# A change to a kernel

A Trainium2 kernel in raw Bass. Each change is traced through the code before it is run; then its result is given, and at the end why.

## The inputs

From the reference program:

~~~python
kernel_name = 'mk_adaln_d1_jaxref_r4_0bc225'
~~~

The reference program's inputs, by name, type and shape:

~~~text
L0_attn_x: float32 [8, 2048, 256]
L0_attn_w_qkv: float32 [256, 1536]
L0_attn_b_qkv: float32 [1536]
L0_attn_w_fc: float32 [512, 256]
L0_attn_b_fc: float32 [256]
L0_attn_gamma: float32 [256]
L0_attn_beta: float32 [256]
L0_ffn_W_r: float32 [256, 256]
L0_ffn_W_k: float32 [256, 256]
L0_ffn_W_v: float32 [256, 256]
L0_ffn_mu_r: float32 [256]
L0_ffn_mu_k: float32 [256]
L0_c: float32 [8, 256]
L0_wmod: float32 [256, 1536]
~~~

## The kernel

This version passes the check below. Parts that the changes do not touch are left out, as marked.

~~~python
from contextlib import ExitStack
import concourse.bass as bass
from concourse import mybir
F32 = mybir.dt.float32
F32R = mybir.dt.float32r
ALU = mybir.AluOpType
ACT = mybir.ActivationFunctionType
AX = mybir.AxisListType.X
P = 128
def adaln_block(nc, x, w_qkv, b_qkv, w_fc, b_fc, gamma, beta, w_r, w_k, w_v, mu_r, mu_k, c, wmod, out):
    B, L, D = x.shape
    HD = w_fc.shape[0]
    DX = 64
    H = HD // DX
    KD = D // P
    NP = H // 2
    CT = 512
    CH = L // CT
    NT = CT // P
    LAST = D - 1
    QK = 2 * HD
    SM_SCALE = float(DX) ** -0.5
    EPS_LN, EPS_ATT = 1e-5, 1e-6
    assert (KD, NP, NT, CH) == (2, 4, 4, 4)
    x_v = x.rearrange("b (j t p) d -> b j p t d", p=P, t=NT)
    out_v = out.rearrange("b (j t p) d -> b j p t d", p=P, t=NT)
    with ExitStack() as ctx:
        def sb(name, shape):
            return ctx.enter_context(nc.sbuf_tensor(name, shape, F32))
        def part(name, shape):
            return ctx.enter_context(nc.sbuf_tensor(name, shape, F32R))
        def bank(name):
            return ctx.enter_context(nc.psum_tensor(name, [P, 512], F32))
        def sem(name):
            return ctx.enter_context(nc.semaphore(name))
        gram = bank("gram")
        tr = [bank(f"tr{h}") for h in range(KD)]
        att = [bank(f"att{q}") for q in range(2)]
        work = [bank(f"work{w}") for w in range(3)]
        def r_banks(alone):
            return (att[0], att[1]) if alone else (work[2], work[0])
        def k_banks(alone):
            return (gram, work[2]) if alone else (work[1], work[2])
        def att_banks(j, alone):
            return tr if alone and j == 1 else att
        ident = sb("ident", [P, P])
        ident_c = sb("ident_c", [P, KD, D])
        last_c = sb("last_c", [P, D])
        neg_half, half, quarter, minus_one, eps_att = (
            sb(n, [P, NT]) for n in ("neg_half", "half", "quarter", "minus_one", "eps_att"))
        wqkv_sb = sb("wqkv_sb", [P, KD, 3 * HD])
        wqk_last = sb("wqk_last", [P, QK])
        bv_col = sb("bv_col", [P, NP])
        wfc_c = sb("wfc_c", [P, NP, D])
        w_r_t = sb("w_r_t", [P, KD, D])
        w_k_t = sb("w_k_t", [P, KD, D])
        w_v_t = sb("w_v_t", [P, KD, D])
        mu_col = sb("mu_col", [P, 2, KD])
        wv_t = sb("wv_t", [P, NP, D])
        th_c = sb("th_c", [P, KD * B])
        silu_u = sb("silu_u", [P, KD * B])
        silu = sb("silu", [P, KD * B])
        mod_col = sb("mod_col", [P, 8, B])
        vb_col = sb("vb_col", [P, NP, B])
        col8 = sb("col8", [B, 2])
        fc_mean = sb("fc_mean", [P, NP])
        scratch = nc.dram_tensor("row_scratch", [B, 5 * D + QK], F32)
        rows = sb("rows", [P, 4, D])
        g_row = sb("g_row", [P, D])
        mod_now = sb("mod_now", [P, 4])
        wvf_hi = part("wvf_hi", [P, KD, D])
        wvf_lo = part("wvf_lo", [P, KD, D])
        d_now = sb("d_now", [P, KD])
        neg_d = sb("neg_d", [P, 1])
        wqk_aug = sb("wqk_aug", [P, KD, QK])
        wv_aug = sb("wv_aug", [P, NP, D])
        res = sb("res", [P, KD, D])
        g_sb = sb("g_sb", [P, KD, D])
        gq = sb("gq", [P, KD, HD])
        s_max = sb("s_max", [P, NP])
        s_dif = sb("s_dif", [P, NP, DX])
        s_exp = sb("s_exp", [P, NP, DX])
        s_sum = sb("s_sum", [P, NP])
        s_inv = sb("s_inv", [P, NP])
        attn = sb("attn", [P, NP, P])
        m_sb = sb("m_sb", [P, KD, D])
        x_in = sb("x_in", [P, CH, NT, D])
        z = sb("z", [P, 2, NT, D])
        z_t = sb("z_t", [P, CH, KD, CT])
        st_a = sb("st_a", [P, CH, NT, 6])
        ag_a = sb("ag_a", [P, CH, 8, NT])
        ssq = sb("ssq", [P, 2, NT])
        sq = sb("sq", [P, NT, D])
        ve_o = sb("ve_o", [P, 2, NT])
        rs_o = sb("rs_o", [P, 2, NT])
        t_buf = sb("t_buf", [P, NT, D])
        x2 = sb("x2", [P, CH, NT, D])
        st_2 = sb("st_2", [P, 2, NT, 6])
        ag_2 = sb("ag_2", [P, 2, 8, NT])
        z2 = sb("z2", [P, NT, D])
        h2t = sb("h2t", [P, KD, 1 + L])
        mx = sb("mx", [P, 2, 2, KD, CT])
        xr, xk = mx[:, 0], mx[:, 1]
        k_hi, k_lo = (part(n, [P, 2, KD, CT]) for n in ("k_hi", "k_lo"))
        y = sb("y", [P, 2, NT, D])
        dif = t_buf[:].rearrange("p t d -> p (t d)").rearrange("p (k n) -> p k n", k=KD)
        pv_t = gq[:].rearrange("p m (n d) -> p (m n) d", d=D)
        def y_buf(j, alone):
            return x_in[:, j] if alone else y[:, j % 2]
        def k_split(j):
            return k_hi[:, j % 2], k_lo[:, j % 2]
        def o_banks(j, alone):
            return att if alone and j == CH - 1 else work[0:2]
        def mixed(j, alone):
            return (z_t[:, 2 * j - CH], z_t[:, 2 * j - CH + 1]) if alone and j >= CH // 2 else (xr[:, j % 2], xk[:, j % 2])
        wmod_sb = h2t[:, :, 1:1 + 6 * D]
        w_ffn = y[:].rearrange("p s t d -> p (s t d)")[:, 0:3 * KD * D].rearrange(
            "p (n k d) -> p n k d", n=3, k=KD)
        NR = 5 * D + QK
        CB, CA, QB, GB = 0, D, 2 * D, 2 * D + QK
        room8 = mx[0:B].rearrange("p m s k n -> p (m s k n)")
        row8 = room8[:, 0:NR]
        tmp8 = room8[:, NR:NR + 4 * D].rearrange("p (n d) -> p n d", n=4)
        bqk8 = z2[0:B].rearrange("p t d -> p (t d)")
        c_sb, gamma8, beta8, bfc8 = (t_buf[0:B, n] for n in range(4))
        ident_ready = sem("ident_ready")
        const_ready = sem("const_ready")
        pool_step = sem("pool_step")
        c_loaded = sem("c_loaded")
# ... lines 130 to 174 left out
        score_done = sem("score_done")
        sm_step = sem("sm_step")
        s_dif_ready = sem("s_dif_ready")
        exp_done = sem("exp_done")
        attn_ready = sem("attn_ready")
        pv_done = sem("pv_done")
        pv_ready = sem("pv_ready")
        m_done = sem("m_done")
        m_ready = sem("m_ready")
        x_loaded = [sem(f"x_loaded{j}") for j in range(CH)]
        st_a_done = sem("st_a_done")
        ag_a_step = sem("ag_a_step")
        rs_a_ready = sem("rs_a_ready")
        z_ready = sem("z_ready")
        z_turned = sem("z_turned")
        z_used = sem("z_used")
        z_t_ready = sem("z_t_ready")
        x2_rowed = [sem(f"x2_rowed{j}") for j in range(CH)]
        x2_filled = [sem(f"x2_filled{j}") for j in range(CH)]
        att_done = sem("att_done")
        ssq_ready = sem("ssq_ready")
        ve_o_done = sem("ve_o_done")
        rs_o_ready = sem("rs_o_ready")
        t_done = sem("t_done")
        x2_ready = sem("x2_ready")
        st_2_done = sem("st_2_done")
        ag_2_step = sem("ag_2_step")
        rs_2_step = sem("rs_2_step")
        rs_2_ready = sem("rs_2_ready")
        z2_ready = sem("z2_ready")
        z2_turned = sem("z2_turned")
        h2_ready = sem("h2_ready")
        dif_done = sem("dif_done")
        xk_mixed = sem("xk_mixed")
        xr_mixed = sem("xr_mixed")
        k_done = sem("k_done")
        k_pos_ready = sem("k_pos_ready")
        k_sq_ready = sem("k_sq_ready")
        k_hi_ready = sem("k_hi_ready")
        k_lo_ready = sem("k_lo_ready")
        r_done = sem("r_done")
        th_ready = sem("th_ready")
        o_done = sem("o_done")
        ro_ready = sem("ro_ready")
        x2_stored = [sem(f"x2_stored{j}") for j in range(CH)]
        y_end_stored = sem("y_end_stored")
        y_end_ready = sem("y_end_ready")
        y_stored = [sem(f"y_stored{s}") for s in range(2)]
        def wait_past(eng, semaphore, count):
            if not isinstance(count, int) or count > 0:
                eng.wait_ge(semaphore, count)
        block = ctx.enter_context(nc.Block())
        @block.sync
        def _(sp):
            def load_x(b, j):
                sp.dma_start(x_in[:, j], x_v[b, j]).then_inc(x_loaded[j], 16)
            def load_ca_row(b):
                src = scratch[b, CA:CA + D].partition_broadcast(P)
                sp.dma_start(rows[:, 3], src).then_inc(ca_loaded, 16)
            def load_edges(b):
                sp.dma_start(wqk_aug[P - 1:P, KD - 1, :], scratch[b, QB:QB + QK].unsqueeze(0)).then_inc(edge_loaded, 16)
                sp.dma_start(res[P - 1:P, KD - 1, :], scratch[b, CB:CB + D].unsqueeze(0)).then_inc(edge_loaded, 16)
            def load_gates(b):
                src = scratch[b, GB:GB + 2 * D].partition_broadcast(P)
                sp.dma_start(rows[:, 0:2].rearrange("p r d -> p (r d)"), src).then_inc(gates_loaded, 16)
            def load_gb(b):
                src = scratch[b, GB + 2 * D:NR].partition_broadcast(P)
                sp.dma_start(rows[:, 2], src).then_inc(gb_loaded, 16)
            def next_x(b, j):
                sp.wait_ge(z_ready, CH * (b - 1) + j + 1)
                load_x(b, j)
            def next_ca(b):
                sp.wait_ge(m_ready, b)
                sp.wait_ge(wv_ready, b)
                load_ca_row(b)
                load_edges(b)
            def next_gates(b):
                for j in range(CH):
                    sp.wait_ge(x2_rowed[j], 16 * b)
                sp.wait_ge(now_step, 3 * b - 2)
                load_gates(b)
            def next_gb(b):
                sp.wait_ge(now_ready, b)
                load_gb(b)
            def store_x2(b, j):
                sp.wait_ge(x2_ready, CH * b + j + 1)
                sp.dma_start(out_v[b, j], x2[:, j]).then_inc(x2_stored[j], 16)
            def row_x2(b, j):
                sp.dma_start(x2[:, j], rows[:, 1].unsqueeze(1).to_broadcast([P, NT, D])).then_inc(x2_rowed[j], 16)
            def renew_x2(b, j):
                sp.wait_ge(gates_loaded, 16 * (b + 1))
                sp.wait_ge(x2_stored[j], 16 * b)
                sp.wait_ge(z2_ready, CH * (b - 1) + j + 1)
                row_x2(b, j)
            def row_steps(b, far):
                next_gates(b + 1)
                if far:
                    next_x(b + 2, 0)
                    next_x(b + 2, 1)
                store_x2(b, 0)
                renew_x2(b + 1, 0)
                if far:
                    next_x(b + 2, 2)
                store_x2(b, 1)
                renew_x2(b + 1, 1)
                next_gb(b + 1)
                if far:
                    next_x(b + 2, 3)
                store_x2(b, 2)
                renew_x2(b + 1, 2)
                store_x2(b, 3)
                renew_x2(b + 1, 3)
                if far:
                    next_ca(b + 2)
# ... lines 289 to 316 left out
            row_steps(0, True)
            with sp.Fori(1, B - 2) as b:
                row_steps(b, True)
            row_steps(B - 2, False)
            for j in range(CH - 1):
                store_x2(B - 1, j)
            for q in range(2):
                half = slice(2 * q, 2 * q + 2)
                sp.wait_ge(y_end_ready, q + 1)
                sp.dma_start(out_v[B - 1, CH - 1, :, half], y_buf(CH - 1, True)[:, half]).then_inc(y_end_stored, 16)
            sp.wait_ge(y_stored[0], 16 * B * CH // 2)
            sp.wait_ge(y_stored[1], 16 * (B * CH // 2 - 1))
            sp.wait_ge(y_end_stored, 32)
        @block.gpsimd
        def _(pool):
            def build_constants():
                nc.gpsimd.memset(ident[:], 0.0).then_inc(pool_step, 1)
                nc.gpsimd.memset(ident_c[:], -1.0 / D).then_inc(pool_step, 1)
                nc.gpsimd.memset(last_c[:], -1.0 / D).then_inc(pool_step, 1)
                pool.wait_ge(pool_step, 3)
                nc.gpsimd.affine_select(out=ident[:], in_=ident[:], compare_op=ALU.not_equal, fill=1.0, base=0,
                                        pattern=[[-1, P]], channel_multiplier=1).then_inc(ident_ready, 1)
                nc.gpsimd.affine_select(out=ident_c[:], in_=ident_c[:], compare_op=ALU.not_equal, fill=1.0 - 1.0 / D,
                                        base=0, pattern=[[P, KD], [-1, D]], channel_multiplier=1).then_inc(const_ready, 1)
                nc.gpsimd.memset(last_c[:, LAST:D], 1.0 - 1.0 / D).then_inc(const_ready, 1)
                nc.gpsimd.memset(half[:], 0.5).then_inc(const_ready, 1)
                nc.gpsimd.memset(minus_one[:], -1.0).then_inc(const_ready, 1)
                nc.gpsimd.memset(quarter[:], 0.25).then_inc(const_ready, 1)
                nc.gpsimd.memset(eps_att[:], EPS_ATT).then_inc(const_ready, 1)
                nc.gpsimd.memset(neg_half[:], -0.5).then_inc(const_ready, 1)
                nc.gpsimd.memset(attn[:], 0.0).then_inc(const_ready, 1)
                nc.gpsimd.memset(h2t[:, :, 0:1], 0.0).then_inc(const_ready, 1)
                nc.gpsimd.memset(z[:, :, :, LAST:D], 1.0).then_inc(const_ready, 1)
                pool.wait_ge(const_ready, 10)
            def layernorm_factors(i, st, ag, st_done, ag_step, ready, eps):
                pool.wait_ge(st_done, i + 1)
                nc.gpsimd.tensor_tensor(ag[:, 0], st[:, :, 1], st[:, :, 4], ALU.add)
                nc.gpsimd.tensor_tensor(ag[:, 1], st[:, :, 1], st[:, :, 4], ALU.subtract)
                nc.gpsimd.tensor_tensor(ag[:, 2], st[:, :, 2], st[:, :, 5], ALU.add).then_inc(ag_step, 1)
                pool.wait_ge(ag_step, 4 * i + 1)
                nc.gpsimd.tensor_tensor(ag[:, 3], ag[:, 0], half[:], ALU.mult)
                nc.gpsimd.tensor_tensor(ag[:, 4], ag[:, 1], ag[:, 1], ALU.mult)
                nc.gpsimd.tensor_scalar(ag[:, 5], ag[:, 2], 1.0 / D, eps, ALU.mult, ALU.add).then_inc(ag_step, 1)
                pool.wait_ge(ag_step, 4 * i + 2)
                nc.gpsimd.tensor_tensor(ag[:, 4], ag[:, 4], quarter[:], ALU.mult).then_inc(ag_step, 1)
                pool.wait_ge(ag_step, 4 * i + 3)
                nc.gpsimd.tensor_tensor(ag[:, 6], ag[:, 4], ag[:, 5], ALU.add).then_inc(ag_step, 1)
                pool.wait_ge(ag_step, 4 * i + 4)
                nc.gpsimd.tensor_tensor(ag[:, 7], ag[:, 6], neg_half[:], ALU.pow).then_inc(ready, 1)
            def rstd_a(b, j):
                layernorm_factors(CH * b + j, st_a[:, j], ag_a[:, j], st_a_done, ag_a_step, rs_a_ready, EPS_LN)
            def rstd_2(b, j):
                i, ag = CH * b + j, ag_2[:, j % 2]
                layernorm_factors(i, st_2[:, j % 2], ag, st_2_done, ag_2_step, rs_2_step, EPS_LN)
                nc.gpsimd.tensor_tensor(ag[:, 0], ag[:, 3], minus_one[:], ALU.mult).then_inc(rs_2_step, 1)
                pool.wait_ge(rs_2_step, 2 * i + 2)
                nc.gpsimd.tensor_tensor(ag[:, 1], ag[:, 0], ag[:, 7], ALU.mult).then_inc(rs_2_ready, 1)
            def rstd_o(b, j):
                i, s = CH * b + j, j % 2
                pool.wait_ge(ssq_ready, i + 1)
                nc.gpsimd.tensor_tensor(ve_o[:, s], ssq[:, s], eps_att[:], ALU.add).then_inc(ve_o_done, 1)
                pool.wait_ge(ve_o_done, i + 1)
                nc.gpsimd.tensor_tensor(rs_o[:, s], ve_o[:, s], neg_half[:], ALU.pow).then_inc(rs_o_ready, 1)
            def fill_x2(b, j):
                pool.wait_ge(x2_rowed[j], 16 * (b + 1))
                nc.gpsimd.dma_start(x2[:, j], x_v[b, j], accum_op=ALU.add).then_inc(x2_filled[j], 16)
            def prep_wv(b):
                centre_wv(b)
                bias_wv(b)
            def centre_wv(b):
                pool.wait_ge(ca_loaded, 16 * (b + 1))
                wait_past(pool, m_ready, b)
                nc.gpsimd.tensor_tensor(wv_aug[:], wv_t[:], rows[:, 3].unsqueeze(1).to_broadcast([P, NP, D]),
                                        ALU.mult).then_inc(wv_step, 1)
                pool.wait_ge(wv_step, 2 * b + 1)
                nc.gpsimd.tensor_tensor(wv_aug[:, :, 0:LAST], wv_aug[:, :, 0:LAST],
                                        wv_aug[:, :, LAST:D].to_broadcast([P, NP, LAST]), ALU.subtract).then_inc(wv_step, 1)
            def bias_wv(b):
                pool.wait_ge(wv_step, 2 * b + 2)
                pool.wait_ge(vb_ready, 1)
                nc.gpsimd.tensor_copy(wv_aug[:, :, LAST], vb_col[:, :, b]).then_inc(wv_ready, 1)
            def add_y(b, j, alone=False):
                i = CH * b + j
                pool.wait_ge(ro_ready, 2 * i + 2)
                pool.wait_ge(x2_stored[j], 16 * (b + 1))
                nc.gpsimd.dma_start(out_v[b, j], y_buf(j, alone), accum_op=ALU.add).then_inc(y_stored[j % 2], 16)
            def row_steps(b, first, far):
                n = b + 1
                rstd_o(b, 0)
                if not first:
                    add_y(b - 1, 2)
                    fill_x2(b, 2)
                rstd_2(b, 0)
                if first:
                    rstd_o(b, 1)
                    rstd_a(n, 2)
                    rstd_2(b, 1)
                    rstd_o(b, 2)
                    rstd_a(n, 3)
                else:
                    prep_wv(n)
                    rstd_o(b, 1)
                    rstd_2(b, 1)
                    rstd_o(b, 2)
                    add_y(b - 1, 3)
                    fill_x2(b, 3)
                rstd_2(b, 2)
                rstd_o(b, 3)
                if first:
                    prep_wv(n)
                add_y(b, 0)
                fill_x2(n, 0)
                rstd_2(b, 3)
                if far:
                    rstd_a(n + 1, 0)
                    rstd_a(n + 1, 1)
                add_y(b, 1)
                fill_x2(n, 1)
                if far:
                    rstd_a(n + 1, 2)
                    rstd_a(n + 1, 3)
            def last_row(b):
                rstd_o(b, 0)
# ... lines 440 to 454 left out
            for j in range(CH):
                rstd_a(0, j)
            pool.wait_ge(w_copied, 2)
            pool.wait_ge(row8_b_ready, 1)
            centre_wv(0)
            rstd_a(1, 0)
            rstd_a(1, 1)
            bias_wv(0)
            for j in range(CH):
                fill_x2(0, j)
            row_steps(0, True, True)
            with pool.Fori(1, B - 2) as b:
                row_steps(b, False, True)
            row_steps(B - 2, False, False)
            last_row(B - 1)
        @block.scalar
        def _(act):
            def load_weights():
                act.dma_start(bqk8, b_qkv[0:QK].partition_broadcast(B)).then_inc(bias_loaded, 16)
                act.dma_start(bfc8, b_fc.partition_broadcast(B)).then_inc(bias_loaded, 16)
# ... lines 475 to 486 left out
            def tanh_c():
                act.wait_ge(c_turned, 1)
                nc.scalar.activation(th_c[:], work[0][:, 0:KD * B], ACT.Tanh, scale=0.5).then_inc(c_tanh, 1)
            def copy_weights(first, dsts):
                for n, (dst, src) in enumerate(dsts):
                    act.wait_ge(w_turned, first + n + 1)
                    nc.scalar.activation(dst.rearrange("p a d -> p (a d)"), src[:], ACT.Copy).then_inc(w_copied, 1)
            def copy_z_t(b, j):
                i = CH * b + j
                for h in range(KD):
                    act.wait_ge(z_turned, 2 * i + h + 1)
                    nc.scalar.activation(z_t[:, j, h], tr[h][:], ACT.Copy).then_inc(z_t_ready, 1)
            def copy_gram(b):
                act.wait_ge(z_used, CH * (b + 1))
                nc.scalar.activation(g_sb[:, 0], gram[:, 0:D], ACT.Copy)
                nc.scalar.activation(g_sb[:, 1, P:D], gram[:, D:D + P], ACT.Copy).then_inc(g_up_ready, 1)
            def copy_gram_low(b):
                act.wait_ge(gram_turned, b + 1)
                nc.scalar.activation(g_sb[:, 1, 0:P], gram[:, D + P:2 * D], ACT.Copy).then_inc(g_ready, 1)
            def copy_gq(b):
                for m in range(KD):
                    act.wait_ge(gq_done, 2 * b + m + 1)
                    nc.scalar.activation(gq[:, m], att[m][:], ACT.Copy).then_inc(gq_ready, 1)
            def exps(b):
                act.wait_ge(s_dif_ready, b + 1)
                nc.scalar.activation(s_exp[:], s_dif[:], ACT.Exp, scale=SM_SCALE).then_inc(exp_done, 1)
            def copy_pv(b):
                for g in range(2):
                    act.wait_ge(pv_done, 2 * b + g + 1)
                    nc.scalar.activation(pv_t[:, 2 * g:2 * g + 2].rearrange("p n d -> p (n d)"), att[g][:],
                                         ACT.Copy).then_inc(pv_ready, 1)
            def squares(b, j, alone=False):
                i, s = CH * b + j, j % 2
                wait_past(act, ssq_ready, i)
                for t in range(NT):
                    if t % 2 == 0:
                        act.wait_ge(att_done, 2 * i + t // 2 + 1)
                    ins = nc.scalar.activation(sq[:, t], att_banks(j, alone)[t // 2][:, (t % 2) * D:(t % 2 + 1) * D], ACT.Square,
                                               scale=float(D) ** -0.5, accum_out=ssq[:, s, t:t + 1])
                ins.then_inc(ssq_ready, 1)
            def copy_h2(b, j):
                i = CH * b + j
                for h in range(KD):
                    act.wait_ge(z2_turned, 2 * i + h + 1)
                    nc.scalar.activation(h2t[:, h, 1 + j * CT:1 + (j + 1) * CT], tr[h][:], ACT.Identity,
                                         bias=mod_now[:, h:h + 1], scale=mod_now[:, 2 + h:3 + h]).then_inc(h2_ready, 1)
            def take_r(b, j, alone=False):
                i, y_j = CH * b + j, y_buf(j, alone)
                if not alone:
                    wait_past(act, y_stored[j % 2], 16 * (2 * b + j // 2))
                for q in range(2):
                    act.wait_ge(r_done, 2 * i + q + 1)
                    nc.scalar.activation(y_j[:, 2 * q:2 * q + 2].rearrange("p t d -> p (t d)"), r_banks(alone)[q][:],
                                         ACT.Tanh, scale=0.5).then_inc(th_ready, 1)
            def take_k(b, j, alone=False, halves=(0, 1)):
                i = CH * b + j
                for h in halves:
                    k = k_banks(alone)[h]
                    act.wait_ge(k_done, 2 * i + h + 1)
                    nc.scalar.activation(k[:], k[:], ACT.Relu).then_inc(k_pos_ready, 1)
                    act.wait_ge(k_pos_ready, 2 * i + h + 1)
                    nc.scalar.activation(k[:], k[:], ACT.Square).then_inc(k_sq_ready, 1)
                    act.wait_ge(k_sq_ready, 2 * i + h + 1)
                    nc.scalar.activation(k_split(j)[0][:, h], k[:], ACT.Copy).then_inc(k_hi_ready, 1)
            def prep_base_qk(b):
                act.wait_ge(prep_step, 2 * b + 2)
                for k in range(KD):
                    n = P if k < KD - 1 else P - 1
                    nc.scalar.activation(wqk_aug[0:n, k], wqk_last[0:n], ACT.Copy, scale=neg_d[0:n])
                    ins = nc.scalar.activation(res[0:n, k], ident_c[0:n, k], ACT.Copy, scale=d_now[0:n, k:k + 1])
                ins.then_inc(prep_base, 1)
            def make_z2(b, j):
                i, s = CH * b + j, j % 2
                act.wait_ge(rs_2_ready, i + 1)
                for t in range(NT):
                    ins = nc.scalar.activation(z2[:, t], x2[:, j, t], ACT.Identity, bias=ag_2[:, s, 1, t:t + 1],
                                               scale=ag_2[:, s, 7, t:t + 1])
                ins.then_inc(z2_ready, 1)
            def row_steps(b, first):
                n = b + 1
                squares(b, 0)
                copy_z_t(n, 0)
                prep_base_qk(n)
                if first:
                    squares(b, 1)
                    copy_z_t(n, 1)
                    make_z2(b, 0)
                else:
                    take_r(b - 1, 3)
                    take_k(b - 1, 3)
                    make_z2(b, 0)
                    squares(b, 1)
                    copy_z_t(n, 1)
                copy_h2(b, 0)
                squares(b, 2)
                copy_z_t(n, 2)
                take_r(b, 0)
                make_z2(b, 1)
                take_k(b, 0)
                copy_h2(b, 1)
                squares(b, 3)
                make_z2(b, 2)
                copy_z_t(n, 3)
                copy_gram(n)
                copy_gram_low(n)
                copy_h2(b, 2)
                take_r(b, 1)
                take_k(b, 1)
                copy_gq(n)
                make_z2(b, 3)
                exps(n)
                take_r(b, 2)
                take_k(b, 2, halves=(0,))
                copy_pv(n)
                take_k(b, 2, halves=(1,))
                copy_h2(b, 3)
# ... lines 603 to 647 left out
        def _(dve):
            def make_silu():
                dve.wait_ge(c_tanh, 1)
                nc.vector.scalar_tensor_tensor(silu_u[:], th_c[:], 1.0, work[0][:, 0:KD * B], ALU.add,
                                               ALU.mult).then_inc(row8_step, 1)
                dve.wait_ge(row8_step, 1)
                nc.vector.tensor_scalar(silu[:], silu_u[:], 0.5, None, ALU.mult).then_inc(silu_ready, 1)
            def take_mod_col(half, done, bank):
                dve.wait_ge(done, 1)
                flat = mod_col[:].rearrange("p m b -> p (m b)")
                w = KD * B
                for m, add in ((2 * half, 0.0), (2 * half + 1, 1.0)):
                    ins = nc.vector.tensor_scalar(flat[:, m * w:(m + 1) * w], bank[:, m * w:(m + 1) * w], add, None, ALU.add)
                ins.then_inc(mod_col_ready, 1)
            def rows_a():
                centred = row8[:, CB:CB + D]
                dve.wait_ge(rows_a_done, 1)
                dve.wait_ge(bias_loaded, 16 * 2)
                nc.vector.tensor_scalar(row8[:, CA:CA + D], work[0][0:B, D:2 * D], 1.0, None, ALU.add)
                nc.vector.scalar_tensor_tensor(centred, work[0][0:B, 0:D], 0.0, bfc8, ALU.add, ALU.add,
                                               accum_out=col8[:, 0:1]).then_inc(row8_a_read, 1)
                dve.wait_ge(row8_a_read, 1)
                nc.vector.tensor_scalar(col8[:, 1:2], col8[:, 0:1], 1.0 / D, None, ALU.mult).then_inc(row8_step, 1)
                dve.wait_ge(row8_step, 2)
                nc.vector.tensor_scalar(centred, centred, col8[:, 1:2], None,
                                        ALU.subtract).then_inc(row8_ca_ready, 1)
            def rows_bias():
                dve.wait_ge(bias_done, 1)
                for g in range(2):
                    ins = nc.vector.tensor_tensor(row8[:, QB + g * HD:QB + (g + 1) * HD], work[1 + g][0:B, :],
                                                  bqk8[:, g * HD:(g + 1) * HD], ALU.add)
                ins.then_inc(row8_a_ready, 1)
            def take_vb():
                dve.wait_ge(vb_done, 1)
                dve.wait_ge(small_loaded, 16 * 5)
                for p in range(NP):
                    ins = nc.vector.tensor_scalar(vb_col[:, p], work[1][:, p * B:(p + 1) * B], bv_col[:, p:p + 1], None, ALU.add)
                ins.then_inc(vb_ready, 1)
            def rows_b():
# ... lines 687 to 689 left out
                for n in range(2):
                    src, size, sign = work[0][0:B, n * D:(n + 1) * D], tmp8[:, 2 * n], tmp8[:, 2 * n + 1]
                    nc.vector.tensor_scalar(sign, src, -1.0, None, ALU.mult).then_inc(row8_step, 1)
                    dve.wait_ge(row8_step, steps + 1)
                    nc.vector.tensor_tensor(size, sign, src, ALU.max).then_inc(row8_step, 1)
                    dve.wait_ge(row8_step, steps + 2)
                    nc.vector.tensor_scalar(sign, src, 0.0, 2.0, ALU.is_ge, ALU.mult).then_inc(row8_step, 1)
                    nc.vector.tensor_scalar(size, size, 0.25, None, ALU.max).then_inc(row8_step, 1)
                    dve.wait_ge(row8_step, steps + 4)
                    nc.vector.scalar_tensor_tensor(size, sign, -1.0, size, ALU.add, ALU.mult).then_inc(row8_step, 1)
                    dve.wait_ge(row8_step, steps + 5)
                    steps += 5
                nc.vector.tensor_tensor(row8[:, GB:GB + D], tmp8[:, 0], gamma8, ALU.mult)
                nc.vector.tensor_tensor(row8[:, GB + D:GB + 2 * D], tmp8[:, 0], beta8, ALU.mult)
                nc.vector.tensor_scalar(row8[:, GB + 2 * D:NR], tmp8[:, 2], 0.5, None, ALU.mult).then_inc(row8_b_ready, 1)
            def centre_fc():
                dve.wait_ge(wfc_loaded, 16)
                nc.vector.tensor_reduce(fc_mean[:], wfc_c[:], AX, ALU.add).then_inc(fc_step, 1)
                dve.wait_ge(fc_step, 1)
                nc.vector.tensor_scalar(fc_mean[:], fc_mean[:], 1.0 / D, None, ALU.mult).then_inc(fc_step, 1)
                dve.wait_ge(fc_step, 2)
                for p in range(NP):
                    ins = nc.vector.tensor_scalar(wfc_c[:, p], wfc_c[:, p], fc_mean[:, p:p + 1], None, ALU.subtract)
                ins.then_inc(fc_ready, 1)
            def stats_a(b, j):
                i = CH * b + j
                dve.wait_ge(x_loaded[j], 16 * (b + 1))
                for t in range(NT):
                    ins = nc.vector.bn_stats(st_a[:, j, t], x_in[:, j, t])
                ins.then_inc(st_a_done, 1)
            def make_z(b, j, first=False):
                i = CH * b + j
                dve.wait_ge(rs_a_ready, i + 1)
                if not (first and j < 2):
                    dve.wait_ge(z_used, i - 1)
                for t in range(NT):
                    ins = nc.vector.tensor_scalar(z[:, j % 2, t, 0:LAST], x_in[:, j, t, 0:LAST], ag_a[:, j, 3, t:t + 1],
                                                  ag_a[:, j, 7, t:t + 1], ALU.subtract, ALU.mult)
                ins.then_inc(z_ready, 1)
            def make_x2(b, j, mixes=None, alone=False):
                i, s = CH * b + j, j % 2
                wait_past(dve, xk_mixed, CH * b + (max(j - 1, 0) if mixes is None else mixes))
                dve.wait_ge(rs_o_ready, i + 1)
                for t in range(NT):
                    ins = nc.vector.scalar_tensor_tensor(t_buf[:, t], att_banks(j, alone)[t // 2][:, (t % 2) * D:(t % 2 + 1) * D],
                                                         rs_o[:, s, t:t + 1], g_row[:], ALU.mult, ALU.mult)
                ins.then_inc(t_done, 1)
                dve.wait_ge(t_done, i + 1)
                dve.wait_ge(x2_filled[j], 16 * (b + 1))
                nc.vector.tensor_tensor(x2[:, j], t_buf[:], x2[:, j], ALU.add).then_inc(x2_ready, 1)
            def stats_2(b, j):
                i, s = CH * b + j, j % 2
                dve.wait_ge(x2_ready, i + 1)
                for t in range(NT):
                    ins = nc.vector.bn_stats(st_2[:, s, t], x2[:, j, t])
                ins.then_inc(st_2_done, 1)
            def mix(b, j, made=None, alone=False):
                i = CH * b + j
                if not alone:
                    wait_past(dve, r_done, 2 * i - 2)
                    wait_past(dve, k_done, 2 * i - 2)
                wait_past(dve, xk_mixed, i)
                dve.wait_ge(x2_ready, CH * b + (min(j + 2, CH) if made is None else made))
                dve.wait_ge(h2_ready, 2 * i + 2)
                prev = h2t[:, :, j * CT:(j + 1) * CT]
                nc.vector.tensor_tensor(dif, h2t[:, :, 1 + j * CT:1 + (j + 1) * CT], prev, ALU.subtract).then_inc(dif_done, 1)
                dve.wait_ge(dif_done, i + 1)
                for n, (dst, ready) in enumerate(zip(mixed(j, alone), (xr_mixed, xk_mixed))):
                    for h in range(KD):
                        ins = nc.vector.scalar_tensor_tensor(dst[:, h], dif[:, h], mu_col[:, n, h:h + 1], prev[:, h],
                                                             ALU.mult, ALU.add)
                    ins.then_inc(ready, 1)
            def low_k(b, j, alone=False):
                i = CH * b + j
                for h in range(KD):
                    dve.wait_ge(k_hi_ready, 2 * i + h + 1)
                    hi, lo = k_split(j)
                    nc.vector.tensor_tensor(lo[:, h], k_banks(alone)[h][:], hi[:, h].bitcast(F32), ALU.subtract).then_inc(k_lo_ready, 1)
            def gate_o(b, j, alone=False, add=False):
                i, y_j = CH * b + j, y_buf(j, alone)
                dve.wait_ge(th_ready, 2 * i + 2)
                for q in range(2):
                    dve.wait_ge(o_done, 2 * i + q + 1)
                    half = y_j[:, 2 * q:2 * q + 2].rearrange("p t d -> p (t d)")
                    nc.vector.scalar_tensor_tensor(half, half, 1.0, o_banks(j, alone)[q][:], ALU.add, ALU.mult).then_inc(ro_ready, 1)
                    if add:
                        dve.wait_ge(ro_ready, 2 * i + q + 1)
                        nc.vector.tensor_tensor(half, half, x2[:, j, 2 * q:2 * q + 2].rearrange("p t d -> p (t d)"),
                                                ALU.add).then_inc(y_end_ready, 1)
            def take_g(b):
                dve.wait_ge(gates_loaded, 16 * (b + 1))
                nc.vector.tensor_copy(g_row[:], rows[:, 0])
                nc.vector.tensor_copy(mod_now[:], mod_col[:, 4:8, b]).then_inc(now_step, 1)
                dve.wait_ge(now_step, 3 * b + 1)
            def take_wvf(b, alone=False):
# ... lines 785 to 789 left out
                nc.vector.tensor_tensor(wvf, w_v_t[:], rows[:, 2].unsqueeze(1).to_broadcast([P, KD, D]),
                                        ALU.mult).then_inc(now_step, 1)
                dve.wait_ge(now_step, 3 * b + 2)
                nc.vector.tensor_copy(wvf_hi[:], wvf).then_inc(now_step, 1)
# ... lines 794 to 796 left out
            def prep_now(b):
                dve.wait_ge(ca_loaded, 16 * (b + 1))
                nc.vector.tensor_scalar(neg_d[:], rows[:, 3, LAST:D], -1.0, None, ALU.mult).then_inc(prep_step, 1)
                nc.vector.tensor_copy(d_now[:], mod_col[:, 2:4, b]).then_inc(prep_step, 1)
            def prep_qk(b):
                dve.wait_ge(prep_base, b + 1)
                for k in range(KD):
                    n = P if k < KD - 1 else P - 1
                    nc.vector.scalar_tensor_tensor(wqk_aug[0:n, k], wqkv_sb[0:n, k, 0:QK], d_now[0:n, k:k + 1],
                                                   wqk_aug[0:n, k], ALU.mult, ALU.add)
                    ins = nc.vector.scalar_tensor_tensor(res[0:n, k], last_c[0:n], neg_d[0:n], res[0:n, k],
                                                         ALU.mult, ALU.add)
                ins.then_inc(qk_ready, 1)
            def softmax_dif(b):
# ... lines 811 to 822 left out
            def softmax_norm(b):
                dve.wait_ge(exp_done, b + 1)
                nc.vector.tensor_reduce(s_sum[:], s_exp[:], AX, ALU.add).then_inc(sm_step, 1)
                dve.wait_ge(sm_step, 4 * b + 3)
                nc.vector.reciprocal(s_inv[:], s_sum[:]).then_inc(sm_step, 1)
                dve.wait_ge(sm_step, 4 * b + 4)
                for g in range(2):
                    lo = g * DX
                    ins = nc.vector.tensor_tensor(attn[lo:lo + DX, :, lo:lo + DX], s_exp[lo:lo + DX],
                                                  s_inv[lo:lo + DX].unsqueeze(2).to_broadcast([DX, NP, DX]), ALU.mult)
                ins.then_inc(attn_ready, 1)
            def make_m(b):
                dve.wait_ge(m_done, b + 1)
                dve.wait_ge(edge_loaded, 32 * (b + 1))
                nc.vector.tensor_tensor(m_sb[:].rearrange("p k d -> p (k d)"), gram[:],
                                        res[:].rearrange("p k d -> p (k d)"), ALU.add).then_inc(m_ready, 1)
            def row_steps(b, first, far):
                n = b + 1
                take_g(b)
                prep_now(n)
                make_x2(b, 0)
                stats_2(b, 0)
                if first:
                    stats_a(n, 2)
                    stats_a(n, 3)
                    make_x2(b, 1)
                    stats_2(b, 1)
                    make_z(n, 2)
                else:
                    prep_qk(n)
                    low_k(b - 1, 3)
                    make_z(n, 2)
                    make_x2(b, 1)
                    stats_2(b, 1)
                mix(b, 0)
                if first:
                    prep_qk(n)
                else:
                    gate_o(b - 1, 3)
                take_wvf(b)
                make_x2(b, 2)
                stats_2(b, 2)
                low_k(b, 0)
                make_z(n, 3)
                mix(b, 1)
                gate_o(b, 0)
                make_x2(b, 3)
                mix(b, 2)
                low_k(b, 1)
                stats_2(b, 3)
                if far:
                    stats_a(n + 1, 0)
                gate_o(b, 1)
                softmax_dif(n)
                if far:
                    stats_a(n + 1, 1)
                softmax_norm(n)
                if far:
                    make_z(n + 1, 0)
                    make_z(n + 1, 1)
                    stats_a(n + 1, 2)
                low_k(b, 2)
                make_m(n)
                mix(b, 3)
                if far:
                    stats_a(n + 1, 3)
                gate_o(b, 2)
            def last_row(b):
                take_g(b)
                make_x2(b, 0)
                stats_2(b, 0)
                make_x2(b, 1, mixes=0, alone=True)
                stats_2(b, 1)
                low_k(b - 1, 3)
                make_x2(b, 2, mixes=0, alone=True)
                mix(b, 0, made=3)
                gate_o(b - 1, 3)
                stats_2(b, 2)
                mix(b, 1, made=3)
                make_x2(b, 3, mixes=2, alone=True)
                take_wvf(b, alone=True)
                low_k(b, 0)
                stats_2(b, 3)
                mix(b, 2, alone=True)
                gate_o(b, 0)
                low_k(b, 1, alone=True)
                mix(b, 3, alone=True)
                gate_o(b, 1, alone=True)
                low_k(b, 2, alone=True)
                low_k(b, 3, alone=True)
                gate_o(b, 2, alone=True)
                gate_o(b, 3, alone=True, add=True)
            make_silu()
            stats_a(0, 0)
            stats_a(0, 1)
            rows_a()
            dve.wait_ge(const_ready, 10)
            make_z(0, 0, first=True)
            take_mod_col(0, mod_a_done, att[0])
            stats_a(0, 2)
            make_z(0, 1, first=True)
            stats_a(0, 3)
            make_z(0, 2, first=True)
            rows_bias()
            prep_now(0)
            make_z(0, 3, first=True)
            dve.wait_ge(wqkv_loaded, 16)
            prep_qk(0)
            rows_b()
            centre_fc()
            stats_a(1, 0)
            stats_a(1, 1)
            softmax_dif(0)
            take_vb()
            softmax_norm(0)
            make_z(1, 0)
            make_z(1, 1)
            take_mod_col(1, mod_b_done, work[2])
            make_m(0)
            dve.wait_ge(mod_col_ready, 2)
            dve.wait_ge(w_copied, 5)
            row_steps(0, True, True)
            with dve.Fori(1, B - 2) as b:
# ... lines 946 to 949 left out
        def _(pe):
            mm = nc.tensor.matmul
            def mm3(dst, parts, start, stop):
                s_hi, s_lo, m_hi, m_lo = parts
                mm(dst, s_hi, m_lo, start=start, stop=False)
                mm(dst, s_hi, m_hi, start=False, stop=False)
                return mm(dst, s_lo, m_hi, start=False, stop=stop)
            def warm(n):
                for _ in range(n):
                    nc.tensor.transpose(gram[:, 0:P], ident[:], ident[:])
            def turn_c():
                pe.wait_ge(ident_ready, 1)
                warm(8)
                pe.wait_ge(c_loaded, 16)
                for k in range(KD):
                    ins = nc.tensor.transpose(work[0][:, k * B:(k + 1) * B], c_sb[:, k * P:(k + 1) * P], ident[0:B, 0:B])
                ins.then_inc(c_turned, 1)
                warm(22)
            def mod_columns(half, bank):
                for n in range(4):
                    m = 6 * half + n
                    for k in range(KD):
                        ins = mm(bank[:, (4 * half + n) * B:(4 * half + n + 1) * B], wmod_sb[:, k, m * P:(m + 1) * P],
                                 silu[:, k * B:(k + 1) * B], start=(k == 0), stop=(k == KD - 1))
                return ins
# ... lines 975 to 990 left out
            def bias_v():
                pe.wait_ge(row8_a_ready, 1)
                for p in range(NP):
                    for k in range(KD):
                        ins = mm(work[1][:, p * B:(p + 1) * B], wqkv_sb[:, k, QK + p * P:QK + (p + 1) * P], mod_col[:, k, :],
                                 start=(k == 0), stop=(k == KD - 1))
                ins.then_inc(vb_done, 1)
# ... lines 998 to 1005 left out
            def mod_b_columns():
                pe.wait_ge(row8_a_ready, 1)
                mod_columns(1, work[2]).then_inc(mod_b_done, 1)
# ... lines 1009 to 1027 left out
            def turn_and_gram(b, j, first=False):
# ... lines 1029 to 1036 left out
                for h in range(KD):
                    for t in range(NT):
                        ins = nc.tensor.transpose(tr[h][:, t * P:(t + 1) * P], z[:, j % 2, t, h * P:(h + 1) * P], ident[:])
                    ins.then_inc(z_turned, 1)
                if j == 0 and not first:
                    pe.wait_ge(m_ready, b)
                for t in range(NT):
                    for k in range(KD):
                        ins = mm(gram[:, k * D:(k + 1) * D - k * P], z[:, j % 2, t, k * P:(k + 1) * P], z[:, j % 2, t, k * P:D],
                                 start=(j == 0 and t == 0 and k == 0), stop=(j == CH - 1 and t == NT - 1),
                                 skip_group_check=True)
                ins.then_inc(z_used, 1)
# ... lines 1049 to 1064 left out
            def turn_z2(b, j, last=False):
# ... lines 1066 to 1073 left out
                for h in range(KD):
                    for t in range(NT):
                        ins = nc.tensor.transpose(tr[h][:, t * P:(t + 1) * P], z2[:, t, h * P:(h + 1) * P], ident[:])
                    ins.then_inc(z2_turned, 1)
            def ffn_r(b, j, alone=False):
# ... lines 1079 to 1123 left out
            def turn_gram(b):
                pe.wait_ge(g_up_ready, b + 1)
                nc.tensor.transpose(gram[:, D + P:2 * D], g_sb[:, 0, P:D], ident[:]).then_inc(gram_turned, 1)
# ... lines 1127 to 1144 left out
            def wv_attn(b):
                pe.wait_ge(attn_ready, b + 1)
                pe.wait_ge(wv_ready, b + 1)
                for p in range(NP):
                    ins = mm(att[p // 2][:, (p % 2) * D:(p % 2 + 1) * D], attn[:, p], wv_aug[:, p], start=True, stop=True)
                    if p % 2:
                        ins.then_inc(pv_done, 1)
            def make_m(b):
                pe.wait_ge(pv_ready, 2 * b + 2)
                for k in range(KD):
                    for p in range(NP):
                        ins = mm(gram[:, k * D:(k + 1) * D], pv_t[:, p, k * P:(k + 1) * P], wfc_c[:, p], start=(p == 0), stop=(p == NP - 1))
                ins.then_inc(m_done, 1)
            def row_steps(b, first):
                n = b + 1
                attention(b, 0)
                turn_and_gram(n, 0)
                if not first:
                    ffn_r(b - 1, 3)
                    ffn_k(b - 1, 3)
                attention(b, 1)
                if not first:
                    ffn_out(b - 1, 3)
                turn_and_gram(n, 1)
                turn_z2(b, 0)
                attention(b, 2)
                turn_and_gram(n, 2)
                ffn_r(b, 0)
                ffn_k(b, 0)
                turn_z2(b, 1)
                attention(b, 3)
                ffn_out(b, 0)
                turn_and_gram(n, 3)
                turn_z2(b, 2)
                turn_gram(n)
                ffn_r(b, 1)
                ffn_k(b, 1)
                gram_q(n)
                ffn_out(b, 1)
                scores(n)
                ffn_r(b, 2)
                ffn_k(b, 2)
                wv_attn(n)
                turn_z2(b, 3)
                make_m(n)
                ffn_out(b, 2)
# ... lines 1191 to 1238 left out
_INS = ['L0_attn_x', 'L0_attn_w_qkv', 'L0_attn_b_qkv', 'L0_attn_w_fc', 'L0_attn_b_fc', 'L0_attn_gamma', 'L0_attn_beta',
        'L0_ffn_W_r', 'L0_ffn_W_k', 'L0_ffn_W_v', 'L0_ffn_mu_r', 'L0_ffn_mu_k', 'L0_c', 'L0_wmod']
def kernel(**inputs):
# ... lines 1242 to 1247 left out
    for name in _INS:
        a = _np.ascontiguousarray(inputs[name])
        arrays[f"in_{name}_dram"] = a
        args.append(nc.dram_tensor(f"in_{name}_dram", a.shape, _mybir.dt.from_np(a.dtype), kind="ExternalInput").ap())
    shape = arrays["in_L0_attn_x_dram"].shape
    args.append(nc.dram_tensor("out_0_dram", shape, _mybir.dt.float32, kind="ExternalOutput").ap())
# ... lines 1254 to 1257 left out
~~~

## The check

Each version is built for the chip and then run in the instruction-level simulator with its race detector on. The run must end, and the outputs must be finite and agree with the reference within bounds. A version can fail by a data race, a semaphore race, a deadlock, NaN or inf, wrong values, a read of memory that it has not written, or a refusal by the build. The simulator fills memory that was never written with NaN and refuses most reads of bytes that still belong to an earlier tile.

## Change 1, to the kernel above

~~~diff
--- before.py
+++ after.py
@@ -46,8 +46,7 @@
         ident = sb("ident", [P, P])
         ident_c = sb("ident_c", [P, KD, D])
         last_c = sb("last_c", [P, D])
-        neg_half, half, quarter, minus_one, eps_att = (
-            sb(n, [P, NT]) for n in ("neg_half", "half", "quarter", "minus_one", "eps_att"))
+        neg_half, half, quarter, eps_att = (sb(n, [P, NT]) for n in ("neg_half", "half", "quarter", "eps_att"))
         wqkv_sb = sb("wqkv_sb", [P, KD, 3 * HD])
         wqk_last = sb("wqk_last", [P, QK])
         bv_col = sb("bv_col", [P, NP])
@@ -96,7 +95,12 @@
         t_buf = sb("t_buf", [P, NT, D])
         x2 = sb("x2", [P, CH, NT, D])
         st_2 = sb("st_2", [P, 2, NT, 6])
-        ag_2 = sb("ag_2", [P, 2, 8, NT])
+        ag_2 = sb("ag_2", [P, 2, NT, 2])
+        neg_2 = sb("neg_2", [P, 2, NT])
+        st_seen = sb("st_seen", [P, 2, 1])
+        ve_2 = sb("ve_2", [P, 2, NT])
+        rs_2 = sb("rs_2", [P, 2, NT])
+        nm_2 = sb("nm_2", [P, 2, NT])
         z2 = sb("z2", [P, NT, D])
         h2t = sb("h2t", [P, KD, 1 + L])
         mx = sb("mx", [P, 2, 2, KD, CT])
@@ -198,8 +202,9 @@
         t_done = sem("t_done")
         x2_ready = sem("x2_ready")
         st_2_done = sem("st_2_done")
-        ag_2_step = sem("ag_2_step")
-        rs_2_step = sem("rs_2_step")
+        ag_2_done = sem("ag_2_done")
+        rs_2_done = sem("rs_2_done")
+        ve_2_done = sem("ve_2_done")
         rs_2_ready = sem("rs_2_ready")
         z2_ready = sem("z2_ready")
         z2_turned = sem("z2_turned")
@@ -340,37 +345,35 @@
                                         base=0, pattern=[[P, KD], [-1, D]], channel_multiplier=1).then_inc(const_ready, 1)
                 nc.gpsimd.memset(last_c[:, LAST:D], 1.0 - 1.0 / D).then_inc(const_ready, 1)
                 nc.gpsimd.memset(half[:], 0.5).then_inc(const_ready, 1)
-                nc.gpsimd.memset(minus_one[:], -1.0).then_inc(const_ready, 1)
                 nc.gpsimd.memset(quarter[:], 0.25).then_inc(const_ready, 1)
                 nc.gpsimd.memset(eps_att[:], EPS_ATT).then_inc(const_ready, 1)
                 nc.gpsimd.memset(neg_half[:], -0.5).then_inc(const_ready, 1)
                 nc.gpsimd.memset(attn[:], 0.0).then_inc(const_ready, 1)
                 nc.gpsimd.memset(h2t[:, :, 0:1], 0.0).then_inc(const_ready, 1)
                 nc.gpsimd.memset(z[:, :, :, LAST:D], 1.0).then_inc(const_ready, 1)
-                pool.wait_ge(const_ready, 10)
-            def layernorm_factors(i, st, ag, st_done, ag_step, ready, eps):
-                pool.wait_ge(st_done, i + 1)
+                pool.wait_ge(const_ready, 9)
+            def rstd_a(b, j):
+                i, st, ag = CH * b + j, st_a[:, j], ag_a[:, j]
+                pool.wait_ge(st_a_done, i + 1)
                 nc.gpsimd.tensor_tensor(ag[:, 0], st[:, :, 1], st[:, :, 4], ALU.add)
                 nc.gpsimd.tensor_tensor(ag[:, 1], st[:, :, 1], st[:, :, 4], ALU.subtract)
-                nc.gpsimd.tensor_tensor(ag[:, 2], st[:, :, 2], st[:, :, 5], ALU.add).then_inc(ag_step, 1)
-                pool.wait_ge(ag_step, 4 * i + 1)
+                nc.gpsimd.tensor_tensor(ag[:, 2], st[:, :, 2], st[:, :, 5], ALU.add).then_inc(ag_a_step, 1)
+                pool.wait_ge(ag_a_step, 4 * i + 1)
                 nc.gpsimd.tensor_tensor(ag[:, 3], ag[:, 0], half[:], ALU.mult)
                 nc.gpsimd.tensor_tensor(ag[:, 4], ag[:, 1], ag[:, 1], ALU.mult)
-                nc.gpsimd.tensor_scalar(ag[:, 5], ag[:, 2], 1.0 / D, eps, ALU.mult, ALU.add).then_inc(ag_step, 1)
-                pool.wait_ge(ag_step, 4 * i + 2)
-                nc.gpsimd.tensor_tensor(ag[:, 4], ag[:, 4], quarter[:], ALU.mult).then_inc(ag_step, 1)
-                pool.wait_ge(ag_step, 4 * i + 3)
-                nc.gpsimd.tensor_tensor(ag[:, 6], ag[:, 4], ag[:, 5], ALU.add).then_inc(ag_step, 1)
-                pool.wait_ge(ag_step, 4 * i + 4)
-                nc.gpsimd.tensor_tensor(ag[:, 7], ag[:, 6], neg_half[:], ALU.pow).then_inc(ready, 1)
-            def rstd_a(b, j):
-                layernorm_factors(CH * b + j, st_a[:, j], ag_a[:, j], st_a_done, ag_a_step, rs_a_ready, EPS_LN)
+                nc.gpsimd.tensor_scalar(ag[:, 5], ag[:, 2], 1.0 / D, EPS_LN, ALU.mult, ALU.add).then_inc(ag_a_step, 1)
+                pool.wait_ge(ag_a_step, 4 * i + 2)
+                nc.gpsimd.tensor_tensor(ag[:, 4], ag[:, 4], quarter[:], ALU.mult).then_inc(ag_a_step, 1)
+                pool.wait_ge(ag_a_step, 4 * i + 3)
+                nc.gpsimd.tensor_tensor(ag[:, 6], ag[:, 4], ag[:, 5], ALU.add).then_inc(ag_a_step, 1)
+                pool.wait_ge(ag_a_step, 4 * i + 4)
+                nc.gpsimd.tensor_tensor(ag[:, 7], ag[:, 6], neg_half[:], ALU.pow).then_inc(rs_a_ready, 1)
             def rstd_2(b, j):
-                i, ag = CH * b + j, ag_2[:, j % 2]
-                layernorm_factors(i, st_2[:, j % 2], ag, st_2_done, ag_2_step, rs_2_step, EPS_LN)
-                nc.gpsimd.tensor_tensor(ag[:, 0], ag[:, 3], minus_one[:], ALU.mult).then_inc(rs_2_step, 1)
-                pool.wait_ge(rs_2_step, 2 * i + 2)
-                nc.gpsimd.tensor_tensor(ag[:, 1], ag[:, 0], ag[:, 7], ALU.mult).then_inc(rs_2_ready, 1)
+                i, s = CH * b + j, j % 2
+                pool.wait_ge(ve_2_done, i + 1)
+                nc.gpsimd.tensor_tensor(rs_2[:, s], ve_2[:, s], neg_half[:], ALU.pow).then_inc(rs_2_done, 1)
+                pool.wait_ge(rs_2_done, i + 1)
+                nc.gpsimd.tensor_tensor(nm_2[:, s], neg_2[:, s], rs_2[:, s], ALU.mult).then_inc(rs_2_ready, 1)
             def rstd_o(b, j):
                 i, s = CH * b + j, j % 2
                 pool.wait_ge(ssq_ready, i + 1)
@@ -559,8 +562,8 @@
                 i, s = CH * b + j, j % 2
                 act.wait_ge(rs_2_ready, i + 1)
                 for t in range(NT):
-                    ins = nc.scalar.activation(z2[:, t], x2[:, j, t], ACT.Identity, bias=ag_2[:, s, 1, t:t + 1],
-                                               scale=ag_2[:, s, 7, t:t + 1])
+                    ins = nc.scalar.activation(z2[:, t], x2[:, j, t], ACT.Identity, bias=nm_2[:, s, t:t + 1],
+                                               scale=rs_2[:, s, t:t + 1])
                 ins.then_inc(z2_ready, 1)
             def row_steps(b, first):
                 n = b + 1
@@ -743,6 +746,15 @@
                 for t in range(NT):
                     ins = nc.vector.bn_stats(st_2[:, s, t], x2[:, j, t])
                 ins.then_inc(st_2_done, 1)
+                dve.wait_ge(st_2_done, i + 1)
+                wait_past(dve, rs_2_ready, i - 1)
+                nc.vector.tensor_copy(st_seen[:, s], st_2[:, s, 0, 0:1])
+                for t in range(NT):
+                    ins = nc.vector.bn_aggr(ag_2[:, s, t], st_2[:, s, t])
+                ins.then_inc(ag_2_done, 1)
+                dve.wait_ge(ag_2_done, i + 1)
+                nc.vector.tensor_scalar(neg_2[:, s], ag_2[:, s, :, 0], -1.0, None, ALU.mult)
+                nc.vector.tensor_scalar(ve_2[:, s], ag_2[:, s, :, 1], EPS_LN, None, ALU.add).then_inc(ve_2_done, 1)
             def mix(b, j, made=None, alone=False):
                 i = CH * b + j
                 if not alone:
@@ -916,7 +928,7 @@
             stats_a(0, 0)
             stats_a(0, 1)
             rows_a()
-            dve.wait_ge(const_ready, 10)
+            dve.wait_ge(const_ready, 9)
             make_z(0, 0, first=True)
             take_mod_col(0, mod_a_done, att[0])
             stats_a(0, 2)
~~~

### Trace

1. Hunks in order.
   - Constants: `minus_one` goes; `neg_half, half, quarter, eps_att` stay at `[P, NT]`.
   - Buffers: `ag_2` goes from `[P, 2, 8, NT]` to `[P, 2, NT, 2]`; new are `neg_2`, `ve_2`, `rs_2`, `nm_2` (`[P, 2, NT]`) and `st_seen` (`[P, 2, 1]`).
   - Semaphores: `ag_2_step`, `rs_2_step` go; `ag_2_done`, `rs_2_done`, `ve_2_done` come.
   - GpSimd constants: one memset goes, the wait becomes 9. `layernorm_factors` is folded into `rstd_a`. `rstd_2` becomes one pow and one multiply.
   - `make_z2` reads `nm_2` and `rs_2`.
   - `stats_2` gains two waits, a copy, four `bn_aggr`, a wait and two `tensor_scalar`.
   - VectorE's prologue waits for `const_ready` 9.

2. Does `const_ready` still reach its waits? Increments in order: `ident_c` 1, `last_c` tail 2, `half` 3, `quarter` 4, `eps_att` 5, `neg_half` 6, `attn` 7, `h2t` 8, `z` 9. Both printed waits ask 9, so both need every constant finished. `ident` has its own semaphore. No other printed line waits on `const_ready`; unseen parts are not judged.

3. `rstd_a` after the inlining: `ag_a_step` rises at `ag[:, 2]`, `ag[:, 5]`, `ag[:, 4]`, `ag[:, 6]`, four times per call, and the waits are 4i+1 to 4i+4. For i=0 that is 1..4, for i=5 it is 21..24. Index 7 increments `rs_a_ready`, which `make_z` awaits at i+1. Identical to the former helper with its arguments substituted.

4. Operands of the added instructions. `st_2[:, s, t]` is `[P, 6]`, `ag_2[:, s, t]` is `[P, 2]`. The six fields are two triples: the GpSimd code adds fields 1 and 4 and halves them (mean), and scales 2+5 by 1/D plus a quarter of the squared mean difference (variance). Aggregating the two triples gives that same mean and variance, placed at 0 and 1. `ag_2[:, s, :, 0]` is `[P, 4]` with step 2, matching `neg_2[:, s]`. `st_seen[:, s]` and `st_2[:, s, 0, 0:1]` are both `[P, 1]`. All are fp32 in SBUF, one tensor input each, so no two-quadrant hazard arises.

5. Values. `neg_2` = -mean, `ve_2` = var + `EPS_LN`, `rs_2` = ve^-0.5, `nm_2` = -mean·rstd. `make_z2` computes `rs_2`·x + `nm_2`, i.e. (x-mean)·rstd. Formerly bias was `ag[:, 1]` = (-mean)·rstd and scale `ag[:, 7]`. The formula is the same.

6. Are the VectorE read-after-writes covered? The Trainium skill's VectorE page warns that the drain alone does not make a same-engine read safe. `bn_stats` increments `st_2_done`; `dve.wait_ge(st_2_done, i + 1)` precedes the copy and `bn_aggr`. The last `bn_aggr` increments `ag_2_done`; the wait at i+1 precedes both `tensor_scalar`. Each counter rises once per call, and calls run j=0,1,2,3 in each row, so i+1 is exact. The first three `bn_aggr` precede the fourth in VectorE's strict FIFO.

7. GpSimd handoff. Does `ve_2_done` also cover `neg_2`? `neg_2` is written just before `ve_2` by the same FIFO engine, and the increment sits on the later write; `take_g` relies on the same form for `g_row`. GpSimd then waits `ve_2_done >= i+1`, writes `rs_2`, increments `rs_2_done`, and waits i+1 before reading `rs_2`. Thus the pow has landed before `nm_2` and before ScalarE passes `rs_2_ready >= i+1`.

8. Slot reuse of `neg_2`/`ve_2`. At i the slot was last read by GpSimd at i-2, whose final multiply brings `rs_2_ready` to i-1. `wait_past(dve, rs_2_ready, i - 1)`: i=0 gives -1 and i=1 gives 0, both skipped, with no earlier reader; i=2 waits 1; i=3 waits 2; i=4 waits 3. In the loop i is a register expression, so the wait is always issued. The overwrite is closed.

9. `st_2` is rewritten by `bn_stats` before that wait. Is a reader still open? GpSimd no longer reads `st_2`. Its readers are the copy and `bn_aggr` of i-2 on VectorE, and VectorE itself already waited for `ag_2_done >= i-1` in call i-2. `ag_2` is read only by the two `tensor_scalar`; the second's completion feeds `ve_2_done`, then `rs_2_ready`, which the wait in step 8 observes before the next `bn_aggr` on that slot. `st_seen` is only written, and the same chain orders its writes.

10. Slot reuse of `rs_2`/`nm_2`: GpSimd at i overwrites what ScalarE's `make_z2` read at i-2, and `rstd_2` holds no wait on `z2_ready`. Can the overwrite come first? GpSimd waits for `ve_2_done` i+1, which follows VectorE's `stats_2(i)`.
   - j=2: `mix(b, 0)` stands earlier on VectorE and waits `h2_ready >= 2*(4b)+2`; ScalarE issues `copy_h2(b, 0)` after `make_z2(b, 0)` in its FIFO.
   - j=3: `mix(b, 1)` is earlier, so `make_z2(b, 1)` is finished.
   - j=0 and j=1: `mix(b-1, 3)` ended the previous row, which covers `make_z2(b-1, 2)` and `(b-1, 3)`.
   - VectorE's `last_row`: `mix(b, 0, made=3)` precedes `stats_2(b, 2)`, `mix(b, 1, made=3)` precedes `stats_2(b, 3)`.
   Every reuse has its chain through `h2_ready`.

11. Can the new wait on GpSimd close a cycle? Previously `stats_2` never waited for GpSimd.
   - Row 0, i=2 needs `rstd_2(0, 0)`, behind only `rstd_o(0, 0)`. i=3 needs `rstd_2(0, 1)`, behind `rstd_o(0, 1)` and `rstd_a(1, 2)`; `stats_a(1, 2)` is earlier on VectorE.
   - Middle row, `stats_2(b, 0)` needs `rstd_2(b-1, 2)`. `stats_2(b, 1)` needs `rstd_2(b-1, 3)`, behind `add_y(b-1, 0)` and `fill_x2(b, 0)`; VectorE's `make_x2(b, 0)` already needed that fill, and `make_x2(b, 1)` needed the still later `rstd_o(b, 1)`.
   - `stats_2(b, 2)` needs `rstd_2(b, 0)`, which `mix(b, 0)` had needed through `h2_ready`. `stats_2(b, 3)` needs `rstd_2(b, 1)`, which `mix(b, 1)` had needed.
   - VectorE's last row shows the same order; GpSimd's `last_row` is partly left out. Since `mix` already depended on those results, the wait adds no new dependence there.

12. Removed names: no printed line still uses `minus_one`, `ag_2_step`, `rs_2_step` or the old `ag_2` indices. SBUF per partition falls: `ag_2` loses 192 bytes and `minus_one` 16, while the five new buffers add 136. One semaphore is added net.

13. Weighing: constants, counts, values and orderings all closed. The riskiest new access is GpSimd's write of `rs_2` and `nm_2` over ScalarE's operands two tiles back, closed by `dve.wait_ge(h2_ready, 2 * i + 2)` in `mix`. The other is VectorE's rewrite of `ve_2`, closed by `wait_past(dve, rs_2_ready, i - 1)`. Residual risk is an unseen wait or a builder rule on `bn_aggr`. The forecast is that the version passes.

Verdict before the run: it passes the check (chance of passing: 87 in 100).

### Result

The version passed the check. It also gave the right result on a Trainium2 chip.

## Why change 1 passed

A near version failed with a data race:

~~~text
RaceCondition: Single-core race (core 0)
WRITE(ag_2) without proper synchronization with prior op WRITE(ag_2) which is DVE instruction #112, but this WRITE is only synchronized with DVE instructions through #111.
Prior Instruction I-1758 : DVE TensorCopy wait:S[st_2_done]>=1 out=[dt.float32@ag_2_set:[[16, 128], [1, 1]]] in=[dt.float32@st_2_set:[[48, 128], [1, 1]]] 
Current Instruction I-1759 : DVE BNStatsAggregate out=[dt.float32@ag_2_set:[[16, 128], [1, 2]]] in=[dt.float32@st_2_set:[[48, 128], [1, 6]]] 
~~~

From that version to this one:

~~~diff
--- before.py
+++ after.py
@@ -98,4 +98,5 @@
         ag_2 = sb("ag_2", [P, 2, NT, 2])
         neg_2 = sb("neg_2", [P, 2, NT])
+        st_seen = sb("st_seen", [P, 2, 1])
         ve_2 = sb("ve_2", [P, 2, NT])
         rs_2 = sb("rs_2", [P, 2, NT])
@@ -748,5 +749,5 @@
                 dve.wait_ge(st_2_done, i + 1)
                 wait_past(dve, rs_2_ready, i - 1)
-                nc.vector.tensor_copy(ag_2[:, s, 0, 0:1], st_2[:, s, 0, 0:1])
+                nc.vector.tensor_copy(st_seen[:, s], st_2[:, s, 0, 0:1])
                 for t in range(NT):
                     ins = nc.vector.bn_aggr(ag_2[:, s, t], st_2[:, s, t])
~~~

The easiest place to break was the added copy directly before the first `bn_aggr`. Both are VectorE instructions with no wait between them.

The near version wrote `ag_2[:, s, 0, 0:1]` with the copy and then `ag_2[:, s, 0]` with `bn_aggr`, so both wrote the same first element. Its message names the pair: I-1758 `TensorCopy` with `out=[dt.float32@ag_2_set:[[16, 128], [1, 1]]]`, and I-1759 `BNStatsAggregate` with `[1, 2]`. The second write is "only synchronized with DVE instructions through #111", while the copy is #112. `dve.wait_ge(st_2_done, i + 1)` covers the earlier `bn_stats`, not the copy.

The deciding rule comes from the message: two overlapping writes by VectorE instructions need a synchronization, and queue order does not count as one. The VectorE page warns of the same for reads, saying the drain does not make a same-engine read-after-write safe.

Here `nc.vector.tensor_copy(st_seen[:, s], st_2[:, s, 0, 0:1])` writes a buffer nothing else touches, so copy and `bn_aggr` share only the read of `st_2`. The next copy into the same slot follows `dve.wait_ge(ag_2_done, i + 1)` of the earlier calls. `wait_past(dve, rs_2_ready, i - 1)` still protects `neg_2` and `ve_2`.

The trace in hindsight. The forecast was right. Step 9 decided it only briefly: "`st_seen` is only written", with the chain that orders its rewrites. No step asks whether the copy and the next `bn_aggr` may overlap in what they write, which is the hazard the near version met; step 6 treats only reads after writes.

In step 10, "`mix(b-1, 3)` ended the previous row" is inexact, since `gate_o(b, 2)` follows `mix(b, 3)` in `row_steps`, but the order it uses holds.

The counts recount: 9 constants, 192 and 16 bytes lost, 136 added, one semaphore more. The result settles the doubt over `bn_aggr` and the left-out part of GpSimd's `last_row`.

To carry over. When a small instruction is added on VectorE in front of another, check that no bytes it writes are also written by the next one unless a wait on its completion or an explicit drain stands between them; a wait on an older instruction does not cover it.
